# A change to a kernel

A Trainium2 kernel in raw Bass. Each change is traced through the code before it is run; then its result is given, and at the end why.

## The inputs

From the reference program:

~~~python
kernel_name = 'mk_conv_attn_hybrid_d2_conv_nchw256_r4_57004c'
~~~

The reference program's inputs, by name, type and shape:

~~~text
x: float32 [8, 64, 56, 56]
L0_conv_weight: float32 [64, 576]
L1_attn_Wq: float32 [64, 64]
L1_attn_bq: float32 [64]
L1_attn_Wk: float32 [64, 64]
L1_attn_bk: float32 [64]
L1_attn_Wv: float32 [64, 64]
L1_attn_bv: float32 [64]
L1_ffn_gate_w: float32 [64, 16]
L1_ffn_gate_b: float32 [16]
L1_ffn_w1: float32 [16, 64, 128]
L1_ffn_w2: float32 [16, 64, 128]
L1_ffn_w3: float32 [16, 128, 64]
~~~

## The kernel

This version passes the check below. Parts that the changes do not touch are left out, as marked.

~~~python
import concourse.bass as bass
from concourse import mybir
from contextlib import ExitStack
f32 = mybir.dt.float32
f32r = mybir.dt.float32r
i32 = mybir.dt.int32
u32 = mybir.dt.uint32
ALU = mybir.AluOpType
ACT = mybir.ActivationFunctionType
AX = mybir.AxisListType
BATCHES, CHANNELS, SIDE = 8, 64, 56
TOKENS = SIDE * SIDE
ROWS = 8
CHUNK = ROWS * SIDE
CHUNKS = TOKENS // CHUNK
ALL = BATCHES * CHUNKS
# ... lines 17 to 23 left out
SLOTS = 128
SORTED_MOST = TOP * TOKENS // SLOTS + EXPERTS - 1
SLICE = -(-SORTED_MOST // CHUNKS)
PAIRS = SLICE // 2
SORTED_TILES = SLICE * CHUNKS
DIGIT = EXPERTS.bit_length() - 1
LAST_PAIRS = -(-(SORTED_MOST - SLICE * (CHUNKS - 1)) // 2)
ALL_PAIRS = PAIRS * (CHUNKS - 1) + LAST_PAIRS
FX_PARTS = ((0, 3), (3, PAIRS))
OCOLS = CHANNELS + 1
GN_EPS, LN_EPS = 1e-5, 1e-5
ONE = 1
ROWS_MOVED = 16 * TOP * PER
# ... lines 37 to 45 stand in the diff
         (9, "stats", "stats"), (10, "post", "turned2"), (10, "pre", "norm1a"), (11, "post", "gate"), (11, "pre", "norm1b"),
         (12, "post", "logits"), (13, "stats", "mean"), (13, "stats", "deviation"), (14, "stats", "variance"), (14, "stats", "scale"),
         (14, "pre", "apply1"), (15, "post", "picked"), (16, "pre", "turned"), (16, "post", "compared"), (16, "post", "gate_exp"),
         (17, "post", "gates")]
EXPERT_STEPS = sorted(
    (3 + 4 * g + at, order, name, g) for g in range(PAIRS) for at, order, name in
    ((0, 1, "fx"), (1, 3, "hidden"), (2, 4, "gated"), (3, 0, "turn"), (4, 2, "down")))
QUERIES = 3
TOKS = CHUNKS + 2
KEYS = slice(1, CHANNELS)
# ... lines 56 to 58 left out
GROUP = 4
Z_AFTER = 2
PROBS = 7
KEY_TILES = -(-TOKENS // 128)
GIVING = TILES - KEY_TILES
# ... lines 64 to 66 left out
LAST_GROUP = KEY_TILES // GROUP * GROUP - GROUP
assert sum(MAXIMA) == TILES and sum(MAXIMA_ROUTING) == TILES
assert 0 < GIVING < PER and FILLED <= KEY_TILES - OWN
SHIFT = 23
def wait_apart(engine, sem, value):
    engine.wait_ge(sem, value)
    engine.nop(nofuse=True)
def moved(count, parity):
    return (count + 1 - parity) // 2 * ROWS_MOVED
class Link:
    def __init__(self, engine, sem, start):
        self.engine, self.sem, self.start, self.count = engine, sem, start, 0
# ... lines 79 to 82 left out
class At:
    def __init__(self, u, c):
        self.u, self.c, self.static = u, c, isinstance(c, int)
        self.n = CHUNKS * u + c
        self.attends = 0 <= u < BATCHES
        self.ahead = self.attends and not (u == BATCHES - 1 and self.static and c == CHUNKS - 1)
        self.asks = self.attends and self.n + 2 < ALL
        self.ask_at = 18 if c else 17
        self.next_u = u + 1 if self.static and c == CHUNKS - 1 else u
        self.next_c = 0 if self.static and c == CHUNKS - 1 else c + 1
    def index(self, stage):
        return min(max(self.n - LAG[stage], 0), ALL)
    def active(self, stage):
        if stage == "stats":
            return 0 <= self.u + 2 < BATCHES
        return 0 <= self.n - LAG[stage] < ALL
    def scatters(self):
        return [CHUNKS * (self.u - 1) + c for c in SCATTERS[self.c]] if 0 <= self.u - 1 < BATCHES else []
    def combines(self):
        if self.n >= LATE:
            return [(2, ALL - 2 * CHUNKS + self.n - LATE)] if self.n <= LAST else []
# ... lines 104 to 118 stand in the diff
        return (self.n - LAG[stage]) // CHUNKS
    def pair_count(self):
        return LAST_PAIRS if self.static and self.chunk("experts") == CHUNKS - 1 else PAIRS
    def pairs_before(self):
        index = self.index("experts")
# ... lines 124 to 144 stand in the diff
        body(At(*divmod(n, CHUNKS)))
FIRST = At(-2, CHUNKS - 1)
LEADS = [At(-1, c) for c in range(CHUNKS)]
ZEROS_AT = (1, 2, 3, 4)
def build(nc, x, conv_w, wq, bq, wk, bk, wv, bv, gate_w, gate_b, w1, w2, w3, out):
    def scratch(name, shape):
        return nc.dram_tensor(name, shape, f32, kind="Internal").ap()
    sorted_x = [scratch(f"sorted_x{p}", (2 * ALL_PAIRS * SLOTS, 2 * CHANNELS)) for p in range(2)]
    sorted_y = [scratch(f"sorted_y{p}", (2 * ALL_PAIRS * SLOTS, CHANNELS)) for p in range(2)]
    kept = scratch("kept", (ALL, TILE, PER * CHANNELS))
    x_v = x.rearrange("b c h w -> b c (h w)")
    out_v = out.rearrange("b c h w -> b c (h w)")
    ctx = ExitStack()
    with ctx:
# ... lines 159 to 164 left out
        before = sb("before", [TILE, TILE])
# ... lines 166 to 201 left out
        k_a = [sb(f"k_a{p}", [128, KEY_TILES * 128], f32r) for p in range(2)]
        v_s = [sb(f"v_s{p}", [128, KEY_TILES, CHANNELS]) for p in range(2)]
# ... lines 204 to 231 left out
        digit = sb("digit", [TILE, SLICE])
        digits = sb("digits", [TILE, CHUNKS, SLICE])
# ... lines 234 to 237 left out
        fx = sb("fx", [SLOTS, SLICE, 2, CHANNELS])
        fxT = sb("fxT", [128, 2 * SLOTS], f32r)
        th = sb("th", [SLOTS, 2, HIDDEN])
        up = sb("up", [SLOTS, 2, HIDDEN])
        hid = sb("hid", [SLOTS, 2, HIDDEN])
        hidT = sb("hidT", [HIDDEN, 2 * SLOTS])
        fy = [sb(f"fy{p}", [SLOTS, SLICE, CHANNELS]) for p in range(2)]
# ... lines 245 to 250 left out
        out_s = sb("out_s", [CHANNELS, CHUNK])
# ... lines 252 to 258 left out
        names = """weights_in w12_in w_twice wt_done wt_ready aug_link aug_ready qk_prod_done qk_hi_ready qk_ready consts pool_chain
# ... lines 260 to 263 left out
            qa_ready max_done max_red maxneg_ready shiftT_done shift_ready s_done p_ready pv_done
# ... lines 265 to 268 left out
            ht_ready y_done fy_ready fy_out0 fy_out1 gathered0 gathered1 tc_in0 tc_in1 c_link c_ready c_t_done out_ready
            stored""".split()
        s = {n: ctx.enter_context(nc.semaphore(n)) for n in names}
        block = ctx.enter_context(nc.Block())
        def cols(c):
            return bass.ds(c * CHUNK, CHUNK)
        def tiles(c):
            return bass.ds(c * PER, PER)
# ... lines 277 to 280 left out
        def keys_of(p, c):
# ... lines 282 to 285 left out
            return [(0, own, k[:, KEY_TILES - OWN:KEY_TILES, 0:TILE]), (own, CHUNK, k[:, 0:FILLED, TILE:128])]
# ... lines 287 to 293 left out
        def _(sp):
            sp.wait_ge(started, 1)
            for half in range(2):
                for c in range(CHUNKS):
                    sp.dma_start(first_image[c][64 * half:64 * half + 64, :], x_v[0, :, c * CHUNK:(c + 1) * CHUNK])\
                        .then_inc(s["image_in"], 16)
            for half in range(2):
                sp.dma_start(raw_w[64 * half:64 * half + 64, :], conv_w).then_inc(s["weights_in"], 16)
            for m, w in enumerate((wq, wk, wv)):
                sp.dma_start(raw_a[:, m, :], w).then_inc(s["weights_in"], 16)
            for to, bias in ((wq_a[:, 0, 0:1], bq), (wk_a[:, 1, 0:1], bk), (wv_a[:, 0, 0:1], bv), (wv_a[:, 1, 0:1], bv)):
                sp.dma_start(to, bias.rearrange("(c a) -> c a", a=1)).then_inc(s["weights_in"], 16)
            sp.dma_start(gate_bb[:], gate_b.rearrange("(a c) -> a c", a=1).partition_broadcast(TILE)
                         .rearrange("p a c -> p (a c)")).then_inc(s["weights_in"], 16)
            for half in range(2):
                sp.dma_start(gate_s[64 * half:64 * half + 64, :], gate_w).then_inc(s["weights_in"], 16)
            def load_halo(b, c, count):
                wait_apart(sp, s["xconv_ready"], ONE + count)
                for half in range(2):
                    rows = halo(At(b - 1, c), half)
                    first = c * ROWS - 1 + half + rows.start
                    sp.dma_start(xh[64 * half:64 * half + 64, rows, :].rearrange("p h w -> p (h w)"),
                                 x_v[b, :, bass.ds(first * SIDE, (rows.stop - rows.start) * SIDE)])\
                        .then_inc(s["xh_in"], 16)
                for half in range(2):
                    sp.dma_start(x_now[64 * half:64 * half + 64, :],
                                 x_v[b, :, bass.ds(c * CHUNK + half * (CHUNK // 2), CHUNK // 2)]).then_inc(s["xh_in"], 16)
            def load_slice(at, part):
                nxt = At(at.next_u, at.next_c) if at.static else None
                active, b, c, count = (at.active("experts"), at.batch("experts"), at.chunk("experts") + 1, PAIRS) \
                    if nxt is None else \
                    (nxt.active("experts"), nxt.batch("experts"), nxt.chunk("experts"), nxt.pair_count())
                first, last = FX_PARTS[part]
                if active and first < count:
                    if part == 0:
                        for parity in range(2):
                            wait_apart(sp, s[f"scattered{parity}"], moved((b + 1) * CHUNKS, parity))
                    if at.active("experts"):
                        wait_apart(sp, s["fx_t_done"], ONE + at.pairs_before() + min(last, at.pair_count()))
                    last = min(last, count)
                    sp.dma_start(fx[:, 2 * first:2 * last, :, :].rearrange("p t a c -> p t (a c)"),
                                 sorted_x[b % 2][bass.ds((c * SLICE + 2 * first) * SLOTS, 2 * (last - first) * SLOTS)]
                                 .rearrange("(t p) c -> p t c", p=SLOTS)).then_inc((s["fx_a_in"], s["fx_b_in"])[part], 16)
            def load_stats(at):
                n = at.n + 2 * CHUNKS
                wait_apart(sp, s["stats_done"], ONE + n)
                for half in range(2):
                    sp.dma_start(x_st[64 * half:64 * half + 64, :], x_v[at.u + 2, :, cols(at.c)])\
                        .then_inc(s["x_st_in"], 16)
            def load_expert_weights(pair):
                wait_apart(sp, s["w12_ready"], ONE + pair)
                for half in range(2):
                    for m, w in enumerate((w1, w2)):
                        sp.dma_start((th, up)[m][64 * half:64 * half + 64],
                                     w[bass.ds(pair * 2, 2)].rearrange("e c h -> c e h")).then_inc(s["w12_in"], 16)
            def give(at):
                wait_apart(sp, s["xn_ready"], ONE + at.index("pre") + 1)
# ... lines 351 to 356 stand in the diff
            def body(at, following=None):
# ... lines 358 to 363 stand in the diff
                                 kept[bass.ds(k, 1)].rearrange("a p c -> (a p) c")).then_inc(s[f"tc_in{k % 2}"], 16)
                if at.active("post"):
                    r = at.index("post")
                    wait_apart(sp, s["o_used"], ONE + r + 1)
                    sp.dma_start(kept[bass.ds(r, 1)].rearrange("a p c -> (a p) c"),
                                 t_now[:].rearrange("p a c -> p (a c)")).then_inc(s["t_out_dma"], 16)
                if at.active("pre") and following is not None:
                    b, c = following
                    load_halo(b, c, at.index("pre") + 1)
                if at.active("pre") and at.c == CHUNKS - 1:
# ... lines 374 to 395 stand in the diff
            load_stats(LEADS[0])
            for at, nxt in zip(LEADS, LEADS[1:] + [At(0, 0)]):
                load_halo(nxt.u + 1, nxt.c, at.index("pre") + 1)
                if nxt.u < 0:
                    load_stats(nxt)
            give(LEADS[-1])
            for n in range(LAST + 1):
                at, nxt = [At(*divmod(m, CHUNKS)) for m in (n, n + 1)]
                body(at, (nxt.u + 1, nxt.c) if nxt.u + 1 < BATCHES else None)
            sp.wait_ge(s["stored"], ONE + 16 * ALL)
        @block.gpsimd
        def _(pool):
# ... lines 408 to 427 left out
            for first, last in FX_PARTS:
                for j in range(2 * (last - first)):
                    chain(g.memset(digit[:, 2 * first + j:2 * first + j + 1], float(EXPERTS ** j)))
            chain(g.iota(expert_i[:], pattern=[[1, EXPERTS]], base=0, channel_multiplier=0))
            chain(g.iota(tile_i[:], pattern=[[SLOTS, SORTED_TILES]], base=0, channel_multiplier=0))
# ... lines 433 to 437 left out
            for p in range(2):
                chain(g.memset(v_s[p][96:128, :, :], 0.0))
                chain(g.memset(v_s[p][0:TILE, :, 0:1], 1.0))
                chain(g.memset(key_tiles(p)[:, FILLED:KEY_TILES, TILE:128].bitcast(f32), 0.0))
# ... lines 442 to 449 left out
            chain(g.memset(fy[0][:], 0.0))
            g.memset(gn_q[:], 0.0).then_inc(s["consts"], 1)
            def zero(p, c):
                many = min(SLICE, 2 * ALL_PAIRS - c * SLICE)
                for half in range(2):
                    g.dma_start(sorted_x[p][c * SLICE * SLOTS:(c * SLICE + many) * SLOTS, half * CHANNELS:(half + 1) * CHANNELS]
                                .rearrange("(t p) c -> p t c", p=SLOTS), fy[0][:, 0:many, :])\
                        .then_inc(s["zeroed"], 16)
            def scatter(m, j):
                b, c = divmod(m, CHUNKS)
                if j == 0:
                    scatter_waits(m, b)
                for k in range(TOP):
                    g.indirect_dma_start(
                        out=sorted_x[b % 2], out_offset=bass.IndirectOffsetOnAxis(ap=slot[:, b % 4, k, c * PER + j:c * PER + j + 1], axis=0),
                        in_=xn2[:, c * PER + j, :, :].bitcast(f32).rearrange("p a c -> p (a c)"), in_offset=None).then_inc(s[f"scattered{m % 2}"], 16)
# ... lines 466 to 473 left out
            def gather(k, j):
                b, c = divmod(k, CHUNKS)
                if j == 0:
                    gather_waits(k, b)
                tile = c * PER + j
                for m in range(TOP):
                    g.indirect_dma_start(
                        out=got[k % 2][m][:, j, :], out_offset=None, in_=sorted_y[b % 2],
                        in_offset=bass.IndirectOffsetOnAxis(ap=slot[:, b % 4, m, tile:tile + 1], axis=0)).then_inc(s[f"gathered{k % 2}"], 16)
            def gather_waits(k, b):
                for parity in range(2):
                    wait_apart(pool, s[f"fy_out{parity}"], ONE + ((b + 1) * CHUNKS + 1 - parity) // 2 * 16)
                if k >= 1:
                    wait_apart(pool, s["c_ready"], ONE + k - 1)
                wait_apart(pool, s["slots_ready"], ONE + b + 1)
            def norm1(at):
                wait_apart(pool, s["ln_link"], ONE + (at.index("pre") + 1) * 6)
                g.tensor_tensor(ln_s[:, 3, :], ln_s[:, 2, :], minus_half[0:TILE, :], ALU.pow).then_inc(s["ln_rstd"], 1)
            def norm2(at):
                wait_apart(pool, s["ln2_link"], ONE + (at.index("post") + 1) * 6)
                g.tensor_tensor(ln2_s[:, 3, :], ln2_s[:, 2, :], minus_half[0:TILE, :], ALU.pow).then_inc(s["r_rstd"], 1)
            def group_rstd(b):
                wait_apart(pool, s["gn_var_ready"], ONE + b + 1)
                g.tensor_tensor(gn_rstd[:], gn_var[:], minus_half[:, 0:1], ALU.pow).then_inc(s["gn_rstd_ready"], 1)
# ... lines 498 to 514 stand in the diff
                if at.active("stats") and at.c == CHUNKS - 1:
                    group_rstd(at.u + 2)
            group_rstd(0)
            for at in LEADS:
                norm1(at)
            group_rstd(1)
            iterations(body)
        @block.scalar
        def _(act):
            a = nc.scalar
            act.wait_ge(started, 1)
            def normed(at):
                n = at.index("pre")
                act.wait_ge(s["gn_scale_ready"], ONE + at.batch("pre") + 1)
# ... lines 529 to 532 left out
                for here, rows in parts:
                    last = a.activation(xg[here, rows, 1:1 + SIDE], xh[here, rows, :], ACT.Identity,
                                        bias=gn_bias[here, :], scale=gn_rstd[here, :])
                last.then_inc(s["xg_ready"], 1)
            def tokens(at):
                n = at.index("pre")
# ... lines 539 to 544 left out
            def turned(at):
                n = at.index("pre")
                act.wait_ge(s["xt_done"], ONE + n + 1)
                for first, last, to in keys_of(at.batch("pre") % 2, at.c):
                    done = a.activation(to, ps_y[:, first:last].rearrange("p (t k) -> p t k", k=to.shape[2]), ACT.Copy)
                done.then_inc(s["k_ready"], 1)
            def turned2(at):
                r = at.index("post")
                act.wait_ge(s["r_t_done"], ONE + r + 1)
                act.wait_ge(s["logit_done"], ONE + r)
                a.activation(xn2T[:], ps_y[:, 0:CHUNK], ACT.Copy).then_inc(s["r_t_ready"], 1)
            def gate_exp(at):
                r = at.index("post")
                act.wait_ge(s["gate_d_ready"], ONE + r + 1)
                act.wait_ge(s["gate_ready"], ONE + r)
                a.activation(gate_e[:], gate_d[:], ACT.Exp).then_inc(s["gate_e_ready"], 1)
            def combined(k):
# ... lines 562 to 567 stand in the diff
                    act.wait_ge(s["fx_t_done"], ONE + f + 1)
                    act.wait_ge(s["h_done"], ONE + f)
                    a.activation(fxT[:], ps_z[:, 0:2 * SLOTS], ACT.Copy).then_inc(s["fxT_ready"], 1)
                elif name == "hidden":
                    act.wait_ge(s["h_done"], ONE + f + 1)
                    act.wait_ge(s["hid_ready"], ONE + f)
                    a.activation(th[:], (ps_x if at.attends else ps_s[f % 2])[:].rearrange("p (t m h) -> p t m h", t=2, m=2)[:, :, 0, :],
                                 ACT.Tanh, scale=0.5).then_inc(s["th_ready"], 1)
                elif name == "turn":
                    act.wait_ge(s["ht_done"], ONE + f + 1)
                    act.wait_ge(s["y_done"], ONE + f)
                    a.activation(hidT[:], (ps_z if at.attends else ps_m[0])[:, 0:2 * SLOTS], ACT.Copy).then_inc(s["ht_ready"], 1)
                elif name == "down":
                    act.wait_ge(s["y_done"], ONE + f + 1)
                    if pair == 0:
                        act.wait_ge(s[f"fy_out{at.index('experts') % 2}"], ONE + at.index("experts") // 2 * 16)
                    a.activation(fy[at.index("experts") % 2][:, 2 * pair:2 * pair + 2, :],
                                 (ps_x if at.attends else ps_m[1])[:, 0:2 * CHANNELS].rearrange("p (t c) -> p t c", c=CHANNELS),
                                 ACT.Copy, scale=0.5).then_inc(s["fy_ready"], 1)
            events = {"normed": normed, "tokens": tokens, "turned": turned,
                      "turned2": turned2, "gate_exp": gate_exp}
            def next_queries(n):
                act.wait_ge(s["q_done"], ONE + n + 1)
                a.activation(q_a[:, bass.ds(n % QUERIES, 1), :].rearrange("p a c -> p (a c)"), ps_y[:, 0:CHUNK], ACT.Copy)\
                    .then_inc(s["qa_ready"], 1)
            def next_shift(n):
                wait_apart(act, s["shiftT_done"], ONE + n + 1)
                a.activation(q_a[0:1, bass.ds(n % QUERIES, 1), :].rearrange("p a c -> p (a c)"), ps_y[0:1, 0:CHUNK], ACT.Copy)\
# ... lines 596 to 602 stand in the diff
                    if i == Z_AFTER and at.active("post"):
                        act.wait_ge(s["pv_done"], ONE + (at.index("post") + 1) * KEY_TILES)
                        act.wait_ge(s["outp_done"], ONE + at.index("post"))
                        a.activation(z_s[:], ps_o[:, 0:CHUNK], ACT.Copy).then_inc(s["z_ready"], 1)
                    for step, stage, name in STEPS:
                        if step == i and name in events and at.active(stage):
                            events[name](at)
                    for place, k in at.combines():
                        if i == COMBINED_AT[place]:
                            combined(k)
                    for step, name, mine, pair in experts:
                        if step == i:
                            expert(mine, name, pair)
# ... lines 616 to 631 left out
        def _(dve):
# ... lines 633 to 636 left out
            def expert_weights(pair):
                dve.wait_ge(s["w12_in"], ONE + (pair + 1) * 4 * 16)
                for m, raw in enumerate((th, up)):
                    hi, lo = [part[:, bass.ds(pair * 2, 2), m * HIDDEN:(m + 1) * HIDDEN] for part in w12]
                    v.tensor_copy(hi, raw[:]).then_inc(s["w12_link"], 1)
                    dve.wait_ge(s["w12_link"], ONE + pair * 2 + m + 1)
                    last = v.tensor_tensor(lo, raw[:], hi.bitcast(f32), ALU.subtract)
                last.then_inc(s["w12_ready"], 1)
                dve.wait_ge(s["w12_ready"], ONE + pair + 1)
# ... lines 646 to 654 left out
            def stats(at):
# ... lines 656 to 660 left out
                else:
                    dve.wait_ge(s["x_st_in"], ONE + (n - CHUNKS + 1) * 32)
                    v.bn_stats(gn_stats[:, bass.ds(at.c, 1), :].rearrange("p a b -> p (a b)"), x_st[:]).then_inc(s["stats_done"], 1)
# ... lines 664 to 682 left out
            def border(at):
                n = at.index("pre")
# ... lines 685 to 688 left out
            def conv(at):
                n = at.index("pre")
# ... lines 691 to 694 left out
            def norm1a(at):
                n = at.index("pre")
                dve.wait_ge(s["tok_ready"], ONE + n + 1)
                centre(Link(dve, s["ln_link"], n * 6), tok[:, tokens_of(n), :], ln_c, ln_s)
            def norm1b(at):
                spread(Link(dve, s["ln_link"], at.index("pre") * 6 + 3), ln_c, ln_s)
            def apply1(at):
                n, p = at.index("pre"), at.batch("pre") % 2
# ... lines 703 to 706 left out
                else:
                    parts = [(slice(0, OWN), v_s[p][0:TILE, KEY_TILES - OWN:KEY_TILES, KEYS]),
                             (slice(OWN, PER), v_give[:, :, KEYS])]
                    dve.wait_ge(s["given"], ONE + at.batch("pre") * (TILE // GIVEN) * 16)
                for here, token in parts:
                    last = v.tensor_tensor(token, ln_c[:, here, KEYS], ln_s[:, 3, here].unsqueeze(2)
                                           .to_broadcast([TILE, here.stop - here.start, CHANNELS - 1]), ALU.mult)
                link(last)
                dve.wait_ge(s["xt_done"], ONE + n)
                for here, token in parts:
                    last = v.tensor_copy(xn[:, here, 0, KEYS], token)
                link(last)
                for here, token in parts:
                    last = v.tensor_tensor(xn[:, here, 1, KEYS], token, xn[:, here, 0, KEYS].bitcast(f32), ALU.subtract)
                last.then_inc(s["xn_ready"], 1)
            def next_queries(n):
                dve.wait_ge(s["qa_ready"], ONE + n + 1)
                here = bass.ds(n % QUERIES, 1)
                flat = lambda ap: ap.rearrange("p a c -> p (a c)")
                v.tensor_tensor(flat(q_b[:, here, :]), ps_y[:, 0:CHUNK], flat(q_a[:, here, :]).bitcast(f32), ALU.subtract)\
# ... lines 727 to 736 left out
            def attended(at):
                r = at.index("post")
# ... lines 739 to 749 left out
            def norm2a(at):
                r = at.index("post")
                dve.wait_ge(s["o_used"], ONE + r + 1)
                centre(Link(dve, s["ln2_link"], r * 6), t_now[:], ln2_c, ln2_s)
            def norm2b(at):
                spread(Link(dve, s["ln2_link"], at.index("post") * 6 + 3), ln2_c, ln2_s)
            def apply2(at):
                r = at.index("post")
# ... lines 758 to 761 left out
                hi, lo = [xn2[:, tiles(at.chunk("post")), part, :] for part in range(2)]
# ... lines 763 to 766 left out
            def logits(at):
                r = at.index("post")
# ... lines 769 to 777 left out
            def picked(at):
                link = Link(dve, s["r_link"], at.index("post") * 4 + 1)
# ... lines 780 to 783 left out
            def compared(at):
                here, link = tiles(at.chunk("post")), Link(dve, s["r_link"], at.index("post") * 4 + 2)
                link(v.tensor_copy(top_f[:], top8_i[:, :, 0:TOP]))
                for m, pick in enumerate((pick1, pick2)):
                    last = v.tensor_tensor(pick[:, :, here].rearrange("p e t -> p t e"),
# ... lines 789 to 791 left out
            def gates_of(at):
                r, b, here = at.index("post"), at.batch("post"), tiles(at.chunk("post"))
# ... lines 794 to 796 left out
                link(v.reciprocal(gates[:, b % 4, 0, here], gate_d[:]))
                v.tensor_tensor(gates[:, b % 4, 1, here], gate_e[:], gates[:, b % 4, 0, here], ALU.mult)\
# ... lines 799 to 807 left out
            def route_rank(b, link):
                link(v.tensor_tensor_scan(flat3(upto), not_first[:], flat3(in_tile), 0.0, ALU.mult, ALU.add))
                link(v.tensor_scalar(total_i[:], upto[:, :, TILES - 1], float(SLOTS - 1), None, ALU.add))
# ... lines 811 to 814 left out
            def route_runs(b, link):
                shift = SLOTS.bit_length() - 1
# ... lines 817 to 828 left out
            def route_experts(b, link, part):
# ... lines 830 to 835 left out
                if part == 4:
                    link(v.tensor_scalar(tile_expert_f[:], tile_expert_f[:], float(EXPERTS - 1), None, ALU.min))
                    link(v.tensor_tensor(digits[:], tile_expert_f[:].rearrange("p (a b) -> p a b", b=SLICE),
                                         digit[:].unsqueeze(1).to_broadcast([TILE, CHUNKS, SLICE]), ALU.mult))
                    for m, (first, last) in enumerate(FX_PARTS):
                        one = v.tensor_reduce(code_f[:, :, m], digits[:, :, 2 * first:2 * last], AX.X, ALU.add)
                    link(one)
                    v.tensor_copy(codes[:, b % 4, :, :], code_f[:]).then_inc(s["experts_ready"], 1)
            def expert(at, name, pair):
                f = at.pairs_before() + pair
                if name == "gated":
                    dve.wait_ge(s["th_ready"], ONE + f + 1)
                    both = (ps_x if at.attends else ps_s[f % 2])[:].rearrange("p (t m h) -> p t m h", t=2, m=2)
# ... lines 849 to 853 left out
            def combine(k):
                b, c = divmod(k, CHUNKS)
                dve.wait_ge(s[f"gathered{k % 2}"], (k // 2 + 1) * ROWS_MOVED)
                dve.wait_ge(s[f"tc_in{k % 2}"], ONE + (k // 2 + 1) * 16)
                link = Link(dve, s["c_link"], k * 2)
                first, second = got[k % 2]
# ... lines 860 to 863 left out
                link(v.tensor_tensor(first[:], first[:], second[:], ALU.add))
                dve.wait_ge(s["c_t_done"], ONE + k)
                v.tensor_tensor(t_out[:, :, 0:CHANNELS], tc[k % 2][:], first[:], ALU.add).then_inc(s["c_ready"], 1)
            events = {"normed": border, "convolved": conv, "norm1a": norm1a, "norm1b": norm1b,
                      "apply1": apply1, "residual": attended, "norm2a": norm2a, "norm2b": norm2b, "apply2": apply2,
                      "logits": logits, "picked": picked, "compared": compared,
                      "gates": gates_of,
                      "stats": stats, "deviation": last_of_image(deviation), "scale": last_of_image(scale)}
            def body(at):
                routes = at.c == 0 and at.active("post")
                b = at.batch("post")
                codes_at = {4: 0, 5: 1, 9: 2, 13: 3, 17: 4} if at.c == 3 and 0 <= at.u - 1 < BATCHES else {}
                done = 0
# ... lines 877 to 883 stand in the diff
                        done = reach
                    for step, stage, name in STEPS:
                        if step == i and name in events and at.active(stage):
                            events[name](at)
                    for place, k in at.combines():
                        if i == COMBINE_AT[place]:
                            combine(k)
                    for step, name, mine, pair in experts:
                        if step == i:
                            expert(mine, name, pair)
# ... lines 894 to 924 left out
            minus = lambda m, many: raw_a[:, m, 0:1].to_broadcast([CHANNELS, many])
# ... lines 926 to 966 left out
        def _(pe):
# ... lines 968 to 970 left out
            def maxima(n, u, which):
                for m in which:
# ... lines 973 to 981 left out
                    for first, last, keys in keys_of(u % 2, kb):
                        done = t.matmul(ps_m[m % 2][0:TILE, first:last],
                                        q_a[:, bass.ds(n % QUERIES, 1), j * TILE:(j + 1) * TILE].rearrange("p a c -> p (a c)"),
# ... lines 985 to 992 left out
            def scores(at, i):
# ... lines 994 to 997 left out
                t_of = at.n * KEY_TILES + i
                if t_of >= 2:
                    pe.wait_ge(s["p_ready"], ONE + t_of - 1)
                keys, now = slice(i * 128, (i + 1) * 128), bass.ds(at.n % QUERIES, 1)
                t.matmul(ps_s[t_of % 2][:, 0:CHUNK], k_a[p][:, keys], q_a[:, now, :].rearrange("p a c -> p (a c)"),
                         start=True, stop=False)
                t.matmul(ps_s[t_of % 2][:, 0:CHUNK], k_a[p][:, keys], q_b[:, now, :].rearrange("p a c -> p (a c)"),
                         start=False, stop=True).then_inc(s["s_done"], 1)
            def weigh(n, u, first):
                if first == 0:
                    pe.wait_ge(s["z_ready"], ONE + n)
                    pe.wait_ge(s["given"], ONE + (u + 1) * (TILE // GIVEN) * 16)
                for i in range(first, KEY_TILES if first == LAST_GROUP else first + GROUP):
                    pe.wait_ge(s["p_ready"], ONE + n * KEY_TILES + (i + 1))
                    side = 64 * (i % 2)
                    t.matmul(ps_o[side:side + CHANNELS, 0:CHUNK], v_s[u % 2][:, i, :], prob[(n * KEY_TILES + i) % PROBS][:],
                             start=(i < 2), stop=(i >= KEY_TILES - 2)).then_inc(s["pv_done"], 1)
# ... lines 1015 to 1023 left out
            def conv(at):
                n = at.index("pre")
# ... lines 1026 to 1036 left out
            def tokens(at):
                n = at.index("pre")
# ... lines 1039 to 1043 left out
            def turned(at):
                n = at.index("pre")
# ... lines 1046 to 1052 left out
            def queries(n, u, c):
                bank_y.take(("q_ready", n + 1))
                pe.wait_ge(s["k_ready"], ONE + n + 1)
                for first, last, keys in keys_of(u % 2, c):
                    t.matmul(ps_y[:, first:last], qk_hi[:], keys, start=True, stop=False)
                    done = t.matmul(ps_y[:, first:last], qk_lo[:], keys, start=False, stop=True)
                done.then_inc(s["q_done"], 1)
            def attended(at):
                r = at.index("post")
# ... lines 1062 to 1067 left out
            def turned2(at):
                r = at.index("post")
                bank_y.take(("r_t_ready", r + 1))
                wait_apart(pe, s["r_xn_ready"], ONE + r + 1)
                for j in range(PER):
                    last = t.transpose(ps_y[:, j * TILE:(j + 1) * TILE], xn2[:, at.chunk("post") * PER + j, :, :].bitcast(f32).rearrange("p a c -> p (a c)"), ident[0:TILE, 0:TILE])
                last.then_inc(s["r_t_done"], 1)
            def gate(at):
                r = at.index("post")
# ... lines 1077 to 1081 left out
            def combined(k):
                bank_y.take(("out_ready", k + 1))
                wait_apart(pe, s["c_ready"], ONE + k + 1)
# ... lines 1085 to 1107 left out
            def expert(at, name, pair):
                f = at.pairs_before() + pair
                if name == "fx":
                    if pair == FX_PARTS[0][0]:
                        pe.wait_ge(s["fx_a_in"], ONE + (at.index("experts") + 1) * 16)
                    if pair == FX_PARTS[1][0]:
                        pe.wait_ge(s["fx_b_in"], ONE + (at.batch("experts") * (CHUNKS - 1) + at.chunk("experts") + 1) * 16)
                    if pair == 0:
                        pe.wait_ge(s["w3_in"], ONE + 16)
                        pe.wait_ge(s["experts_ready"], ONE + at.batch("experts") + 1)
                    bank_z.take(("fxT_ready", f + 1))
                    for j in range(2):
                        last = t.transpose(ps_z[:, j * SLOTS:(j + 1) * SLOTS],
                                           fx[:, 2 * pair + j, :, :].rearrange("p a b -> p (a b)"), ident[:])
                    last.then_inc(s["fx_t_done"], 1)
                    for part, (first, last) in enumerate(FX_PARTS):
                        if pair == first:
                            code = pe.value_load(
                                codes[0:1, at.batch("experts") % 4, bass.ds(at.chunk("experts"), 1), part:part + 1]
                                .rearrange("p a b -> p (a b)"), min_val=0, max_val=EXPERTS ** (2 * (last - first)) - 1)
                            for j in range(2 * (last - first)):
                                picked[2 * (f - pair + first) + j] = (code >> (j * DIGIT)) & (EXPERTS - 1)
                elif name == "hidden":
                    (bank_x if at.attends else bank_h[f % 2]).take(("hid_ready", f + 1))
                    pe.wait_ge(s["fxT_ready"], ONE + f + 1)
                    for j in range(2):
                        for part in range(2):
                            last = t.matmul((ps_x if at.attends else ps_s[f % 2])[:, j * 2 * HIDDEN:(j + 1) * 2 * HIDDEN], fxT[:, j * SLOTS:(j + 1) * SLOTS],
                                            w12[part][:, bass.ds(picked[2 * f + j], 1), :].rearrange("p a b -> p (a b)"),
                                            start=(part == 0), stop=(part == 1))
                    last.then_inc(s["h_done"], 1)
                elif name == "turn":
                    (bank_z if at.attends else bank_turn).take(("ht_ready", f + 1))
                    pe.wait_ge(s["hid_ready"], ONE + f + 1)
                    for j in range(2):
                        last = t.transpose((ps_z if at.attends else ps_m[0])[:, j * SLOTS:(j + 1) * SLOTS], hid[:, j, :],
                                           ident[:])
                    last.then_inc(s["ht_done"], 1)
                elif name == "down":
                    (bank_x if at.attends else bank_down).take(("fy_ready", f + 1))
                    pe.wait_ge(s["ht_ready"], ONE + f + 1)
                    for j in range(2):
                        last = t.matmul((ps_x if at.attends else ps_m[1])[:, j * CHANNELS:(j + 1) * CHANNELS], hidT[:, j * SLOTS:(j + 1) * SLOTS],
                                        w3s[:, bass.ds(picked[2 * f + j], 1), :].rearrange("p a b -> p (a b)"),
# ... lines 1152 to 1156 left out
            def body(at):
                pre, post = (at.index(n) for n in ("pre", "post"))
                if at.n <= ALL:
                    bank_x.readers = [("fy_ready", at.pairs_before())]
                    bank_z.readers = [("ht_ready", at.pairs_before()), ("xconv_ready", pre)]
                if at.n == ALL:
                    for bank in bank_h:
                        bank.readers = [("p_ready", ALL * KEY_TILES)]
                    for bank in (bank_turn, bank_down):
                        bank.readers = [("max_red", ALL * TILES)]
                bank_y.readers = [] if at.attends and at.c else \
                    [("k_ready", pre), ("logit_used", post), ("out_ready", at.combined_before()),
                     ("rank_ready", min(max(at.u - (at.c == 0), 0), BATCHES)),
                     ("gn_var_ready", min(max(at.u + 2, 0), BATCHES))]
# ... lines 1171 to 1177 stand in the diff
                    if at.ahead:
                        maxima(at.n + 1, at.next_u, range(done, min(done + 1, reach)))
                    first = i - 1 - GROUP
                    if i % GROUP == 1 and first >= 0 and at.attends:
                        weigh(at.n, at.u, first)
                    if i == 1 and at.active("post"):
                        weigh(at.index("post"), at.batch("post"), LAST_GROUP)
                    if at.ahead:
                        maxima(at.n + 1, at.next_u, range(min(done + 1, reach), reach))
                        done = reach
                    if i == at.ask_at and at.asks:
                        queries(at.n + 2, *divmod(at.n + 2, CHUNKS))
                    for step, stage, name in STEPS:
                        if step == i and name in events and at.active(stage):
# ... lines 1192 to 1195 left out
                    for step, name, mine, pair in experts:
                        if step == i:
                            expert(mine, name, pair)
# ... lines 1199 to 1201 left out
                    if routes and i == 19:
                        route_total(at.batch("post"))
                    if routes and i == 20:
                        route_rank(at.batch("post"))
# ... lines 1206 to 1243 left out
def kernel(**inputs):
# ... lines 1245 to 1249 left out
    for name in INPUTS:
        a = np.ascontiguousarray(inputs[name])
        arrays[f"in_{name}"] = a
        args.append(nc.dram_tensor(f"in_{name}", a.shape, mybir.dt.from_np(a.dtype), kind="ExternalInput").ap())
    args.append(nc.dram_tensor("out_x", (BATCHES, CHANNELS, SIDE, SIDE), f32, kind="ExternalOutput").ap())
    build(nc, *args)
    return run_bass_kernel_spmd(nc, [arrays], core_ids=[0]).results[0]["out_x"]
~~~

## The check

Each version is built for the chip and then run in the instruction-level simulator with its race detector on. The run must end, and the outputs must be finite and agree with the reference within bounds. A version can fail by a data race, a semaphore race, a deadlock, NaN or inf, wrong values, a read of memory that it has not written, or a refusal by the build. The simulator fills memory that was never written with NaN and refuses most reads of bytes that still belong to an earlier tile. The race detector takes semaphore waits and drains, with what follows from them, as order. Queue order serves between TensorE's matmuls and transposes, except in the row-tile case below; on another engine it does not order a compute instruction's write after an earlier compute instruction's read, whatever the distance. It also counts as data races, when nothing orders them, two engines on one PSUM bank and 32-partition quadrant, reads included; two matmuls from different row tiles of one tiling mode into one bank and quadrant; and two Pool instructions in which different Q7 cores both read or both write the same 16 partitions, the cores being counted from each operand's start partition. A wait on an engine's compute instruction covers its earlier compute instructions. Most reads of SBUF or PSUM bytes last written under another tensor's name are refused, padding included.

## Change 1, to the kernel above

~~~diff
--- before.py
+++ after.py
@@ -37,9 +37,11 @@
 assert SLICE % 2 == 0 and TOKENS % CHUNK == 0 and 0 < LAST_PAIRS <= FX_PARTS[0][1]
 LAG = {"pre": -CHUNKS, "post": 1, "experts": CHUNKS + 4}
 SCATTERS = ((0,), (1, 2), (3, 4), (5, 6), (), (), ())
+ROW, ROWS_AT = 3, (8, 13, 18, 23)
 COMBINES = {5: (0, 1), 6: (2, 3), 8: (4, 5), 9: (6,)}
 COMBINE_AT, COMBINED_AT = (0, 18, 21), (2, 21, 23)
 LATE = ALL + 5
+LATE_CHUNK = ALL - 2 * CHUNKS
 LAST = LATE + 2 * CHUNKS - 1
 STEPS = [(0, "pre", "normed"), (1, "pre", "conv"), (2, "pre", "convolved"), (3, "pre", "tokens"),
          (4, "post", "attended"), (4, "post", "residual"), (6, "post", "norm2a"), (7, "post", "norm2b"), (8, "post", "apply2"),
@@ -104,15 +106,19 @@
         image, place = (self.u - 3, self.c + CHUNKS) if self.c < 3 else (self.u - 2, self.c)
         chunks = COMBINES[place] if place in COMBINES and 0 <= image < BATCHES - 2 else ()
         return [(slot + 2 - len(chunks), CHUNKS * image + c) for slot, c in enumerate(chunks)]
+    def steps(self):
+        return 2 * KEY_TILES if self.n == ALL else KEY_TILES
     def moves(self):
         out = [("scatter", m, j) for m in self.scatters() for j in range(PER)]
         back = [("gather", k, j) for _, k in At(*divmod(self.n + 1, CHUNKS)).combines() for j in range(PER)]
-        return out + back if self.c else (back + 4 * [("none", 0, 0)])[:8] + out
+        return out + back if self.c else back + out
     def stores(self):
         if self.attends:
             return [self] if self.active("experts") else []
-        ends = self.n == ALL + LAG["experts"] - 1
-        return [At(*divmod(n, CHUNKS)) for n in range(self.n - 1, self.n + ends) if ALL <= n < ALL + LAG["experts"]]
+        turn = ALL + LAG["experts"] - CHUNKS
+        ends = self.n in (turn - 1, ALL + LAG["experts"] - 1)
+        first = self.n if self.n in (ALL, turn) else self.n - 1
+        return [At(*divmod(n, CHUNKS)) for n in range(first, self.n + ends) if ALL <= n < ALL + LAG["experts"]]
     def combined_before(self):
         return sum(len(At(*divmod(n, CHUNKS)).combines()) for n in range(self.n))
     def batch(self, stage):
@@ -124,21 +130,24 @@
         return index // CHUNKS * ALL_PAIRS + index % CHUNKS * PAIRS
     def chunk(self, stage):
         return self.index(stage) - CHUNKS * self.batch(stage)
-def alone_pairs():
-    bodies = [At(*divmod(n, CHUNKS)) for n in range(ALL, ALL + LAG["experts"])]
-    return [(at, pair) for at in bodies for pair in range(at.pair_count())]
+def alone_pairs(at):
+    turn = ALL + LAG["experts"] - CHUNKS
+    bodies = range(ALL, turn) if at.n < turn else range(turn, ALL + LAG["experts"])
+    return [(mine, pair) for mine in (At(*divmod(n, CHUNKS)) for n in bodies) for pair in range(mine.pair_count())]
 def expert_steps(at):
     if at.attends:
         return [(i, name, at, pair) for i, _, name, pair in EXPERT_STEPS
                 if at.active("experts") and pair < at.pair_count()]
-    steps, pairs = [], alone_pairs()
+    if not at.active("experts"):
+        return []
+    steps, pairs = [], alone_pairs(at)
     here = [k for k, (mine, _) in enumerate(pairs) if mine.n == at.n]
-    if here and here[-1] == len(pairs) - 1:
+    if here[-1] == len(pairs) - 1:
         here += [len(pairs) + k for k in range(3)]
     for place, k in enumerate(here):
         for name, behind in (("fx", 0), ("hidden", 1), ("gated", 1), ("down", 3), ("turn", 2)):
             if 0 <= k - behind < len(pairs):
-                steps.append((1 + 4 * place, name) + pairs[k - behind])
+                steps.append((at.steps() - KEY_TILES + 1 + 4 * place, name) + pairs[k - behind])
     return steps
 def iterations(body):
     for n in range(LAST + 1):
@@ -351,6 +360,15 @@
                 for q in range(TILE // GIVEN):
                     sp.dma_start(v_s[at.batch("pre") % 2][TILE:128, q:FILLED:TILE // GIVEN, :],
                                  v_give[q * GIVEN:(q + 1) * GIVEN, :, :]).then_inc(s["given"], 16)
+            def store_experts(at):
+                for mine in at.stores():
+                    e, b, many = mine.index("experts"), mine.batch("experts"), 2 * mine.pair_count()
+                    wait_apart(sp, s["fy_ready"], ONE + mine.pairs_before() + mine.pair_count())
+                    if b >= 2:
+                        for parity in range(2):
+                            wait_apart(sp, s[f"gathered{parity}"], moved((b - 1) * CHUNKS, parity))
+                    sp.dma_start(sorted_y[b % 2][bass.ds(mine.chunk("experts") * (SLICE * SLOTS), many * SLOTS)]
+                                 .rearrange("(t p) c -> p t c", p=SLOTS), fy[e % 2][:, 0:many, :]).then_inc(s[f"fy_out{e % 2}"], 16)
             def store_out(k):
                 wait_apart(sp, s["out_ready"], ONE + k + 1)
                 sp.dma_start(out_v[k // CHUNKS, :, cols(k % CHUNKS)], out_s[:]).then_inc(s["stored"], 16)
@@ -358,6 +376,8 @@
                 if at.active("stats"):
                     load_stats(at)
                 for _, k in at.combines():
+                    if k >= LATE_CHUNK + 2:
+                        continue
                     if k >= 1:
                         wait_apart(sp, s["c_ready"], ONE + k - 1)
                     sp.dma_start(tc[k % 2][:].rearrange("p a c -> p (a c)"),
@@ -374,22 +394,18 @@
                     give(at)
                 if 0 <= at.n < EXPERTS // 2:
                     load_expert_weights(at.n)
+                if not at.attends:
+                    store_experts(at)
                 load_slice(at, 0)
                 for place, k in at.combines():
                     if place == 0:
                         store_out(k)
                 load_slice(at, 1)
                 for place, k in at.combines():
-                    if place:
+                    if place == 1:
                         store_out(k)
-                for mine in at.stores():
-                    e, b, many = mine.index("experts"), mine.batch("experts"), 2 * mine.pair_count()
-                    wait_apart(sp, s["fy_ready"], ONE + mine.pairs_before() + mine.pair_count())
-                    if b >= 2:
-                        for parity in range(2):
-                            wait_apart(sp, s[f"gathered{parity}"], moved((b - 1) * CHUNKS, parity))
-                    sp.dma_start(sorted_y[b % 2][bass.ds(mine.chunk("experts") * (SLICE * SLOTS), many * SLOTS)]
-                                 .rearrange("(t p) c -> p t c", p=SLOTS), fy[e % 2][:, 0:many, :]).then_inc(s[f"fy_out{e % 2}"], 16)
+                if at.attends:
+                    store_experts(at)
             load_halo(0, 0, 0)
             sp.wait_ge(s["stats_done"], ONE + CHUNKS)
             sp.dma_start(w3s[:], w3.rearrange("e h c -> h e c")).then_inc(s["w3_in"], 16)
@@ -498,17 +514,20 @@
             def body(at):
                 if at.n == CHUNKS:
                     pool.wait_ge(s["zeroed"], 4 * 16 * CHUNKS)
-                moves = at.moves()
-                for place in range(max(len(moves), 5)):
-                    if place == 3 and at.active("post"):
-                        norm2(at)
-                    if place == 4 and at.active("pre"):
+                if at.active("post"):
+                    norm2(at)
+                later = ROW if len(at.moves()) > ROW and (at.c or at.moves()[0][0] == "gather") else 0
+                if later == 0 and at.active("pre"):
+                    norm1(at)
+                for place, (kind, chunk, j) in enumerate(at.moves()):
+                    if later and place == later and at.active("pre"):
                         norm1(at)
-                    for kind, chunk, j in moves[place:place + 1]:
-                        if kind == "scatter":
-                            scatter(chunk, j)
-                        elif kind == "gather":
-                            gather(chunk, j)
+                    if place % ROW == 0 and at.attends:
+                        wait_apart(pool, s["s_done"], ONE + at.n * KEY_TILES + ROWS_AT[place // ROW])
+                    if kind == "scatter":
+                        scatter(chunk, j)
+                    else:
+                        gather(chunk, j)
                 if at.n in ZEROS_AT:
                     for k in range(at.n - ZEROS_AT[0], 2 * CHUNKS, len(ZEROS_AT)):
                         zero(*divmod(k, CHUNKS))
@@ -562,6 +581,13 @@
                 act.wait_ge(s["c_t_done"], ONE + k + 1)
                 act.wait_ge(s["stored"], ONE + k * 16)
                 a.activation(out_s[:], ps_y[0:CHANNELS, 0:CHUNK], ACT.Copy).then_inc(s["out_ready"], 1)
+                if k >= LATE_CHUNK:
+                    wait_apart(act, s["out_ready"], ONE + k + 1)
+                    act.dma_start(out_v[k // CHUNKS, :, cols(k % CHUNKS)], out_s[:]).then_inc(s["stored"], 16)
+                    if k + 2 < ALL:
+                        wait_apart(act, s["c_ready"], ONE + k + 1)
+                        act.dma_start(tc[k % 2][:].rearrange("p a c -> p (a c)"),
+                                      kept[bass.ds(k + 2, 1)].rearrange("a p c -> (a p) c")).then_inc(s[f"tc_in{k % 2}"], 16)
             def expert(at, name, pair):
                 f = at.pairs_before() + pair
                 if name == "fx":
@@ -596,7 +622,7 @@
                     .then_inc(s["shift_ready"], 1)
             def body(at):
                 experts = expert_steps(at)
-                for i in range(KEY_TILES):
+                for i in range(at.steps()):
                     if at.attends:
                         act.wait_ge(s["s_done"], ONE + at.n * KEY_TILES + (i + 1))
                         a.activation(prob[(at.n * KEY_TILES + i) % PROBS][:], ps_s[(at.n * KEY_TILES + i) % 2][:, 0:CHUNK], ACT.Exp).then_inc(s["p_ready"], 1)
@@ -877,7 +903,7 @@
                 codes_link = Link(dve, s["rt_link"], (at.u - 1) * 25 + 12)
                 link = Link(dve, s["rt_link"], b * 25)
                 experts = expert_steps(at)
-                for i in range(KEY_TILES):
+                for i in range(at.steps()):
                     if at.ahead:
                         reach = max_reach(at, i)
                         reduces(at.n + 1, range(done, reach))
@@ -1171,7 +1197,7 @@
                 routes = at.static and at.c == 0 and at.active("post")
                 done = 0
                 experts = expert_steps(at)
-                for i in range(KEY_TILES):
+                for i in range(at.steps()):
                     if at.attends:
                         scores(at, i)
                     reach = max_reach(at, i)
~~~

### Trace

1. The hunks, in order.
- Constants: `ROW = 3`, `ROWS_AT`, `LATE_CHUNK = 42`.
- `At`: `steps()` is 50 at n = 56; `moves()` loses its padding; `stores()` breaks at `turn` = 56 + 11 − 7 = 60.
- `alone_pairs`, `expert_steps`: the tail pipeline splits into bodies 56–59 and 60–66.
- SP: `store_experts` is factored out; it touches `fy`, `sorted_y`, `fy_out0/1`.
- SP body: no `tc` loads for k ≥ 44; tail expert stores come before `load_slice`; no `store_out` for place 2.
- Pool body: `norm2` first, `norm1` moved, new `s_done` waits.
- ACT `combined`: for k ≥ 42 it stores `out_s` (`stored`) and loads `tc` from `kept` (`tc_in`).
- ACT, DVE, PE loops run to `at.steps()`.

2. Numbers. ALL = 56, KEY_TILES = 25, LATE = 61, LAST = 74. TOP, PER and EXPERTS are left out. With TOP = 2 (`pick1, pick2`), EXPERTS = 8 gives LAST_PAIRS = 4 and breaks the assert; EXPERTS = 16 gives SLICE 10, PAIRS 5, LAST_PAIRS 2, ALL_PAIRS 32. PER = 4 fits the old `[:8]` and `0 < GIVING < PER` with 28 − 25 = 3.

3. Does `ROWS_AT[place // ROW]` overrun? Moves per body: c = 0 has 8 gathers and 4 scatters; c = 1 has 8 scatters and 4 gathers; c = 2 to 5 have 8; c = 6 has none. The highest place is 11, index 3, in range.

4. Can the Pool waits on `s_done` close a cycle? They need PE scores 7, 12, 17, 22 of the same body.
- DVE needs `norm2` at step 8; it is now Pool's first act. `norm1`, needed at step 14, precedes move 3, which is earlier than before.
- c = 0 with only scatters (u = 1, 2): `later` = 0, so `norm1` precedes the scatter, as the old padding arranged.
- c = 5: the second chunk's gather (place 4) waits `c_ready` of the combine at DVE step 18; `norm1` is already past.
- c = 3: SP's `load_slice(at, 0)` waits for this body's scatters, but that `fx` is consumed only in the next body.
- `scatter_waits` is left out. The printed waits form no cycle.

5. Tail expert steps. The first group has 5 + 5 + 5 + 2 = 17 pairs. At n = 56 the steps are 26 to 42, below 50. At n = 59 `here` = 15..19, last step 17. At n = 66 the same shape holds. `pairs_before()` at n = 59 is 6·32 + 30 = 222, plus 2 is 224 = 7·32, so `f` stays continuous across the split. `max_reach`, now called up to i = 49, is left out.

6. `stores()` by hand: n = 56 gives `range(56, 56)`, empty; 57 → [56]; 58 → [57]; 59 → [58, 59]; 60 → empty; 61 → [60]; 66 → [65, 66]. At n = 67, `first` = 66 and `ends` is false, so `range(66, 67)` gives 66, which satisfies `n < ALL + LAG["experts"]` = 67. Body 66 (e = 55) is stored twice. The old formula gives the same repeat at n = 67, so the count agrees with the earlier version; what differs is traced in step 9.

7. Does storing before `load_slice` stall the tail?
- SP body 57 waits `fy_ready` for the pairs of 56; the last `down` is at place 2 of body 57 and needs only `fx` loaded in body 56.
- ACT's `down` for e = 48 (body 59, place 3) waits the store of e = 46, issued in SP body 58.
- SP body 59 stores e = 47, 48 and then loads `fx` for body 60.
- Pool's gather 42 (body 60) waits `fy_out0` ≥ 1 + 25·16 and `fy_out1` ≥ 1 + 24·16, met by stores 0..48.
Every wait has its producer upstream.

8. ACT's DMAs. Both are plain f32 copies between SBUF and DRAM, with no cast, legal on the ACT queue.
- `out_s` is read after `wait_apart(act, s["out_ready"], ONE + k + 1)`, and rewritten after `act.wait_ge(s["stored"], ONE + k * 16)`. Place 2 occurs only for k = 42..55, exactly those ACT takes over; the total stays 56·16 for SP's final wait.
- `tc[k % 2]` is overwritten after `c_ready` ≥ ONE + k + 1, incremented by the add that reads it. SP loads k ≤ 43, ACT loads 44..55: each chunk once.
- `kept[55]` is written by SP in body 56 on `t_out_dma` and now read from ACT's queue in `combined(53)`, n = 72. No printed line waits on `t_out_dma`.

9. The repeated store. Before the change, SP body 67 loaded `tc` for k = 48 and ran `store_out(48)`, with `wait_apart(sp, s["out_ready"], ONE + k + 1)`, ahead of the repeat; a combine and a transpose lay between the two stores. Both blocks are now gone from body 67: k = 48 hits `continue`, and place 2 is not stored.
- Between the stores of e = 55, SP meets `load_slice` in body 66, whose next body 67 is inactive, so it emits nothing. Then come `fy_ready` ≥ ONE + 256 and `gathered` ≥ 21·ROWS_MOVED, all met already.
- Two DMAs to the same 4·128 rows of `sorted_y[1]` therefore leave back to back, each with `.then_inc(fy_out1, 16)`.
- `fy_out1` stands at 1 + 27·16 = 433 after e = 53 and ends at 465.
- Pool's `gather_waits(49, 7)` waits `fy_out1` ≥ 1 + 28·16 = 449. Pool arrives early, since gather 48 needed only combine 46 of body 65.
- The Trainium skill, "DMA: Bandwidth & Descriptors", states that completion is not FIFO per issuing engine, and that two DMAs in flight on one semaphore can fill each other's count. 449 can be met by the first store, the second, or a mix.
- Neither mix proves that either write has landed, and the repeat is ordered with no wait at all. The two writes are also unordered with each other; they carry the same values.

10. Weighing. The printed lines show no deadlock, no illegal operand and no miscount. The first fault met is at n = 66–67: two in-flight increments of `fy_out1` around Pool's wait at 449, with the separating waits removed by this change. The write-over-write on the same rows belongs to the same pair of DMAs and ranks second, because that pair was already unordered before without being reported. The `kept[55]` read comes later, at n = 72, and is undecided. The earlier version tolerated the repeat when it was issued late, which leaves a fair chance that the check tolerates it here too. The forecast is a semaphore race on `fy_out1`.

Verdict before the run: it fails with a semaphore race (chance of passing: 36 in 100).

### Result

The version failed with a data race.

~~~text
RaceCondition: Single-core race (core 0)
WRITE(sorted_y1) without proper synchronization with prior op WRITE(sorted_y1) that updates fy_out1 to 449, but this WRITE only waited on fy_out1 >= 433. Both are SDMA packets (numbered per (queue, engine) ring, over the whole run, in the order their producers registered them): prior is packets on HWDGE queue of SP (qSPDynamicHW) engines 0,1,2,3,4,5,6,7,8,9,10,11,12,13,14,15 (#738 on engine 0); current is packets on HWDGE queue of SP (qSPDynamicHW) engines 0,1,2,3,4,5,6,7,8,9,10,11,12,13,14,15 (#739 on engine 0): same ring (engine 0), but no packet from #738 up to (not including) #739 carries  [cut]
Prior Instruction I-2024 :  SP DMACopy out=[dt.float32@sorted_y1_set+491520:[[64, 128], [8192, 4], [1, 64]]] in=[dt.float32@fy1_set:[[640, 128], [64, 4], [1, 64]]] queue=qSPDynamicHW mode=Copy oob_is_err=True cce_op=AluOpType.bypass single_packet=False ant_dge_precooked=True  update:S[fy_out1]+=16
Current Instruction I-2031 :  SP DMACopy out=[dt.float32@sorted_y1_set+491520:[[64, 128], [8192, 4], [1, 64]]] in=[dt.float32@fy1_set:[[640, 128], [64, 4], [1, 64]]] queue=qSPDynamicHW mode=Copy oob_is_err=True cce_op=AluOpType.bypass single_packet=False ant_dge_precooked=True  update:S[fy_out1]+=16
~~~

## Trying a fix

Step 9 found it: the message's two WRITEs of `sorted_y1` are the store of e = 55 from bodies 66 (I-2024, `fy_out1` to 449) and 67 (I-2031, ordered only after 433). `stores()` must yield nothing at n = 67.

~~~diff
--- before.py
+++ after.py
@@ -118,5 +118,5 @@
         turn = ALL + LAG["experts"] - CHUNKS
         ends = self.n in (turn - 1, ALL + LAG["experts"] - 1)
-        first = self.n if self.n in (ALL, turn) else self.n - 1
+        first = self.n if self.n in (ALL, turn, ALL + LAG["experts"]) else self.n - 1
         return [At(*divmod(n, CHUNKS)) for n in range(first, self.n + ends) if ALL <= n < ALL + LAG["experts"]]
     def combined_before(self):
~~~

At n = 67 the range becomes `range(67, 67)`, so body 66 is stored once; later bodies were already empty. `fy_out1` ends at 449, which is exactly the largest count in `gather_waits` for image 7, so no wait starves. The remaining risk is a fault that the report hid, chiefly the read of `kept[55]` from the ACT queue; its `c_ready` wait has the same count that SP used before the change. Chance of passing: 80 in 100.

The patched version passed the check.

The run confirms that removing the repeated store ends the report, and the check reports no second fault behind it; the patched version was not run on a chip. The patch cures the fault and gives up no part of the change. "`stores()` must yield nothing at n = 67" is too strong: the kernel before the change passed with the repeat. A wait on the first store's full count before the repeat would also order the two writes.

## Why change 1 failed

The Trainium skill, "DMA: Bandwidth & Descriptors", gives the rule: sharing a ring does not order two writes. Before the change, `store_out(48)` waited on a chain that likely began at the `tc` load queued between the stores, whose increments land after each engine's earlier writes. A chip could be harmed (not run): both stores feed one semaphore, so Pool's wait can pass before all rows land.

The trace in hindsight. Step 10 ranked the write pair second "because that pair was already unordered before without being reported". That was assumed, and the printed code speaks against it. Step 9 listed the removed `tc` load and `store_out(48)` but did not ask whether they had ordered the pair. It also let the second store alone meet 449; on each engine that store's increment lands after the first store's, so only the first store or a mix can meet it. Step 10 then said that the earlier version tolerated the repeat "when it was issued late"; the race detector counts waits as order, not elapsed time. Following `tc_in0` through `combine`, `c_ready`, `c_t_done` and `out_ready` back to SP would have shown a likely chain of waits ahead of the old repeat; the PE lines that raise `c_t_done` are left out. With it gone, the two writes are unordered on every schedule, and that ranks above a wait met by mixed increments.

The ambiguity on `fy_out1` goes away with the repeat, so the patched version does not have it. The `kept[55]` read remains there unreported.

To carry over. When a change removes DMAs and waits from between two DMAs that write the same rows, trace whether the removed waits were what ordered them before calling the pair tolerated. Rank an unordered write pair that exists on every schedule above a semaphore ambiguity that comes from the same pair.
